# A change to a kernel

A Trainium2 kernel in raw Bass. Each change is traced through the code before it is run; then its result is given, and at the end why.

## The kernel

This version passes the check below. Parts that the changes do not touch are left out, as marked.

~~~python
from contextlib import ExitStack
import numpy as np
import concourse.bass as bass
from concourse import mybir
F32 = mybir.dt.float32
F16 = mybir.dt.float16
I32 = mybir.dt.int32
I16 = mybir.dt.int16
U32 = mybir.dt.uint32
ALU = mybir.AluOpType
ACT = mybir.ActivationFunctionType
AX = mybir.AxisListType
P = 128
N = 1250
D = 512
E = 21250
NT = -(-N // P)
NPAD = NT * P
LAST = N - (NT - 1) * P
FT = D // P
H = 8
NK = 256
HK = H * 8
EPS = 1e-5
SPAN = 2 * P
NS = -(-E // SPAN)
TAIL = E - (NS - 1) * SPAN
# ... lines 28 to 30 left out
EVEN = (NS - 1) // 16 * 16
LAST_EVEN = LAST // 16 * 16
WIN = 32
NW = NPAD // WIN
CODES = NT * WIN
FIXED = 2
KEYS = 2 * (NS + FIXED)
BLOCK = 44
TABLE = 4 * BLOCK
END = 4096
SHIFT = 3584
CHUNKS = [(0, 512), (512, 512), (1024, N - 1024)]
SPANS = [(0, 256), (256, 512), (768, N - 768)]
PARTS = [(c0, n, o) for c0, n in SPANS for o in range(FT)]
# ... lines 45 to 50 stand in the diff
SPARE = P - LAST
HELD = -(-LAST // SPARE)
WIDTH = -(-HK // (HELD + 1))
OWN = HELD * WIDTH
GUESTS = HK - OWN
NG_LAST = OWN // GS
# ... lines 57 to 62 left out
MOST = (NPAD + BINS * (P - 1)) // P
# ... lines 64 to 69 left out
CLEARS = -(-PLACES * ROW // NPAD)
UNITS = [(f, c0, n) for c0, n in CHUNKS for f in range(FT)]
NU = len(UNITS)
class Places:
    def __init__(self, y_stats, y_inv, y_norm, y_copy, y_keep, queries, q_lag, scores, s_lag, m_lag, sums):
# ... lines 75 to 82 left out
        self.match, self.rows, self.index, self.exps, self.softmax = sums + 4, sums + 5, sums + 6, sums + 5, sums + 11
# ... lines 84 to 86 left out
FINAL.codes, FINAL.match, FINAL.rows, FINAL.index = 15, 16, 16, 17
# ... lines 88 to 94 left out
class AfterTile:
    def __init__(self, i):
        self.add, self.stats, self.root, self.inv, self.norm = (9, 10, 11, 14, 15) if i < NT - 1 else (8, 9, 10, 12, 13)
# ... lines 98 to 110 left out
def lay_out(nc, ctx, k):
    def sb(name, cols, dt=F32, rows=P):
        return ctx.enter_context(nc.sbuf_tensor(name, [rows, cols], dt))
    k.AT = sb("AT", NT * NPAD)
    k.x = sb("x", NT * D)
    k.big = sb("big", 16 * 1024)
    k.outT = sb("outT", FT * NPAD)
# ... lines 118 to 130 left out
    k.xw = k.big[:, 0:5120]
    k.xT = k.big[:, 5120:10240]
    k.stage = k.big[:, 10240:11520]
    k.w0 = k.big[:, 12800:14848]
    k.dinvB = k.big[:, 14848:16128]
    k.ones = k.big[:, 16128:16256]
    k.ei = k.big[0:NS, 0:2 * SPAN].bitcast(I32)
    k.ef = k.big[0:NS, 2 * SPAN:4 * SPAN]
    k.code = k.big[0:NS, 4 * SPAN:6 * SPAN]
    k.ov = k.big[0:NS, 3072:3072 + 4 * NW]
    k.em = k.outT[0:NS, 0:2 * SPAN].bitcast(I32)
    k.emf = k.outT[0:NS, 2 * SPAN:4 * SPAN]
    k.dg = k.outT[:, 0:NT * P]
    k.iotaX = k.outT[:, 1280:1280 + P * BLOCK // 2].bitcast(F16).rearrange("p (s c) -> p s c", c=BLOCK)
    k.iotai = k.outT[:, 4096:4096 + CODES].bitcast(I32)
    k.wmean = k.outT[:, 4480:4480 + D]
    def spare(at, n, rows=P):
# ... lines 148 to 166 stand in the diff
    k.wq = k.qk[:, 0:4096]
    k.keys = k.qk[:, 4096:6144]
    k.takes = k.wq[:, 0:P]
    k.hosts = k.wq[:, P:(1 + HELD) * P].rearrange("p (h c) -> p h c", c=P)
    k.both = k.wq[:, (1 + HELD) * P:(1 + 2 * HELD) * P].rearrange("p (h c) -> p h c", c=P)
    k.routes = k.wq[:, (1 + 2 * HELD) * P:(1 + 3 * HELD) * P]
    k.h1 = [k.gt[:, :], k.h1bc[:, 0:D], k.h1bc[:, D:2 * D]]
    k.agg1 = k.outT
    k.w1 = [k.qT[:, 0:D], k.sca[:, 0:D], k.diag[:, 0:D], k.diag[:, D:2 * D]]
    k.zx = [k.AT[:, t * ROW:(t + 1) * ROW] for t in range(NT)]
    k.zxv = k.AT[:, 0:NT * ROW].rearrange("p (t c) -> p t c", c=ROW)
    k.upper = k.y[:, 0:P]
    k.ones1 = k.y[:, P:2 * P]
    k.xb = [k.x[:, r * NPAD:r * NPAD + ROW] for r in range(XR)]
    k.zT = [k.yT, k.gt]
    k.ident = sb("ident", P)
    k.eps = sb("eps", 1)
    k.thr = sb("thr", NT)
    k.thri = sb("thri", NT, I32)
    k.qcol = sb("qcol", 2, rows=NS)
    k.qcoli = sb("qcoli", 1, I32, rows=NS)
    k.iota8 = sb("iota8", 8)
    k.iota8h = sb("iota8h", 8, F16)
# ... lines 190 to 192 left out
    k.mm = sb("mm", 2, rows=NS)
    k.lh = sb("lh", 4, rows=NW)
    k.st = sb("st", 6 * NT)
    k.mv = sb("mv", 2 * NT)
    k.rs = sb("rs", 2 * NT)
    k.pq = sb("pq", 2 * NT)
    k.degout = sb("degout", NT)
    k.deg = sb("deg", 3 * NT)
    k.dsq = sb("dsq", 3 * NT)
    k.dri = sb("dri", 3 * NT)
    k.comb = sb("comb", NT)
# ... lines 204 to 215 left out
    k.topf = sb("topf", 2 * HK, F16)
# ... lines 217 to 219 left out
    k.posf = sb("posf", 2 * HK, F16)
# ... lines 221 to 239 left out
    k.base = piece(432, BINS)
# ... lines 241 to 258 left out
    k.at = piece(832, SLOTS)
    k.ati = piece(852, SLOTS).bitcast(I32)
    def ps(name, cols, dt=F32):
        return ctx.enter_context(nc.psum_tensor(name, [P, cols], dt))
    k.acc = [ps(f"acc{s}", 3 * 512) for s in range(2)]
    k.tr = [ps(f"tr{s}", 512) for s in range(2)]
    k.banks = banks = [k.acc[s][:, b * 512:(b + 1) * 512] for s in range(2) for b in range(3)]
    k.TK = [k.tr[0][:, :], k.tr[1][:, :]]
    k.YT = banks[1]
    k.G = [banks[0], banks[2]]
    k.ZB = banks[0:2]
    k.RK = banks[4:6]
    k.Q = banks[1]
    k.S = k.acc[1][:, 0:1024].rearrange("p (c n) -> p c n", c=2)
    k.slot = [k.big[:, s * 1024:(s + 1) * 1024] for s in range(16)]
    k.slot += [k.AT[:, NT * NPAD // 2 + s * 1024:NT * NPAD // 2 + (s + 1) * 1024] for s in range(RING * GS - 16)]
    k.few = k.AT[:, 0:NT * NPAD // 2].bitcast(I16)
    k.few0 = k.wide[:, 0:NPAD // 2].bitcast(I16)
    k.Y = [banks[2], banks[5]]
    k.O = [k.tr[0][:, :], k.tr[1][:, :]]
    k.Yh = [banks[3], banks[4], banks[5], banks[1]]
    k.RT = banks[1]
    k.gather_psum = banks[1][:, 0:OWN]
    k.weight_psum = banks[1][:, 128:128 + OWN]
    k.early = [k.tr[0][:, :], k.tr[1][:, :], banks[2], banks[0]]
    k.S1 = [banks[0][:, 0:NK], banks[5][:, 0:NK]]
def program(nc, x_d, xt_d, src_d, dst_d, w0t_d, par_d, wq_d, keys_d, wdu_d, w1_d, b1_d, we_d, out_d):
    k = Net()
    with ExitStack() as ctx:
        k.nc = nc
        lay_out(nc, ctx, k)
        def sem(name):
            return ctx.enter_context(nc.semaphore(name))
        k.consts = sem("consts")
        k.iota_made = sem("iota_made")
        k.iota_ready = sem("iota_ready")
        k.pads_made = sem("pads_made")
# ... lines 296 to 299 left out
        k.x_in = sem("x_in")
        k.xt_in = [sem(f"xt_in{c}") for c in range(len(CHUNKS))]
        k.w_in = sem("w_in")
        k.par_in = sem("par_in")
        k.wq_in = sem("wq_in")
        k.keys_in = sem("keys_in")
        k.b1_in = sem("b1_in")
        k.finished = sem("finished")
        k.rounds_ready = sem("rounds_ready")
        k.xb_ready = sem("xb_ready")
# ... lines 310 to 316 stand in the diff
        k.indeg_psum = sem("indeg_psum")
        k.table_ready = sem("table_ready")
# ... lines 319 to 327 stand in the diff
        k.edgeT_done = sem("edgeT_done")
        k.lowT_ready = sem("lowT_ready")
# ... lines 330 to 336 stand in the diff
        k.at_done = sem("at_done")
        k.degs_ready = sem("degs_ready")
        k.degsq_ready = sem("degsq_ready")
        k.dego_ready = sem("dego_ready")
        k.degosq_ready = sem("degosq_ready")
        k.dg_ready = sem("dg_ready")
        k.dinvB_psum = sem("dinvB_psum")
# ... lines 344 to 417 left out
        block = ctx.enter_context(nc.Block())
# ... lines 419 to 433 left out
def sync_program(sp, k):
    sp.wait_ge(k.edges_pre, 1)
    full, even = (NS - 1) * SPAN, EVEN * SPAN
    for c, d in enumerate((k.dst_d, k.src_d)):
        cols = slice(c * SPAN, (c + 1) * SPAN)
        sp.dma_start(k.ei[0:EVEN, cols], d[0:even].rearrange("(q n) -> q n", n=SPAN)).then_inc(k.edges_in, 16)
    for c, d in enumerate((k.dst_d, k.src_d)):
        cols = slice(c * SPAN, (c + 1) * SPAN)
        sp.dma_start(k.ei[EVEN:NS - 1, cols], d[even:full].rearrange("(q n) -> q n", n=SPAN)).then_inc(k.edges_in, 16)
# ... lines 443 to 446 left out
    xT, xt_d = k.xT.rearrange("p (f n) -> p f n", n=NPAD), k.xt_d.rearrange("(f p) n -> p f n", p=P)
# ... lines 448 to 450 left out
    sp.dma_start(k.x[:, 0:(NT - 1) * D].rearrange("p (t d) -> p t d", d=D),
                 k.x_d[0:(NT - 1) * P, :].rearrange("(t p) d -> p t d", p=P)).then_inc(k.x_in, 16)
    sp.dma_start(k.x[0:LAST_EVEN, (NT - 1) * D:NT * D], k.x_d[(NT - 1) * P:(NT - 1) * P + LAST_EVEN, :]).then_inc(k.x_in, 16)
    sp.dma_start(k.x[LAST_EVEN:LAST, (NT - 1) * D:NT * D], k.x_d[(NT - 1) * P + LAST_EVEN:N, :]).then_inc(k.x_in, 16)
    sp.dma_start(k.par[:, :], k.par_d).then_inc(k.par_in, 16)
    sp.wait_ge(k.stage_zero, 1)
    zeros = k.zs_d.rearrange("(p t) c -> p (t c)", p=P)
    for c0 in range(0, PLACES * ROW, NPAD):
        n = min(NPAD, PLACES * ROW - c0)
        sp.dma_start(zeros[:, c0:c0 + n], k.stage[:, 0:n]).then_inc(k.cleared, 16)
    sp.wait_ge(k.acc_ready, NW)
# ... lines 462 to 467 left out
    for f in range(FT):
        sp.dma_start(k.w1[f], k.w1_d[f * P:(f + 1) * P, :]).then_inc(k.w1_in, 16)
# ... lines 470 to 494 left out
        sp.wait_ge(k.stored[r], landed[0 if r < XR // 2 else 1])
        sp.sem_inc(k.finished, 1)
def pool_program(pool, k):
    pool.memset(k.ei, NO_NODE).then_inc(k.edges_pre, 1)
    pool.iota(k.iotai, pattern=[[1, CODES]], base=0, channel_multiplier=0).then_inc(k.iota_made, 1)
    pool.iota(k.thr32i, pattern=[[WIN, NW]], base=0, channel_multiplier=0)
# ... lines 501 to 507 stand in the diff
    pool.iota(k.iota8i[:, :], pattern=[[1, 8]], base=0, channel_multiplier=0)
    pool.drain()
    pool.tensor_copy(k.thr32, k.thr32i)
    pool.tensor_scalar(k.qcol[:, 0:1], k.qcoli[:, :], -FAR, None, ALU.add)
    pool.tensor_scalar(k.qcol[:, 1:2], k.qcoli[:, :], 1.0, None, ALU.add)
    pool.affine_select(out=k.ident[:, :], in_=k.ident[:, :], compare_op=ALU.not_equal, fill=1.0, base=0,
# ... lines 514 to 522 stand in the diff
    pool.tensor_copy(k.iota8[:, :], k.iota8i[:, :])
# ... lines 524 to 530 stand in the diff
    pool.memset(k.xT.rearrange("p (f n) -> p f n", n=NPAD)[:, :, N:NPAD], 0.0)
    pool.tensor_scalar(k.bins[:, :], k.iota8[:, 0:BINS - 1], 0.5, -1.5, ALU.mult, ALU.add)
# ... lines 533 to 542 stand in the diff
    pool.drain().then_inc(k.dg_ready, 1)
    def loops(t):
        return k.AT[:, t * NPAD + t * P:t * NPAD + (t + 1) * P]
    for t in range(NT):
        pool.wait_ge(k.at_done, (t + 1) * (P // WIN))
        pool.tensor_tensor(loops(t), loops(t), k.ident[:, :], ALU.add).then_inc(k.loops_done, 1)
    pool.wait_ge(k.sums_done, 1)
    for t in range(NT):
# ... lines 551 to 554 left out
        pool.tensor_tensor(loops(t), loops(t), k.ident[:, :], ALU.subtract)
        pool.drain()
        pool.tensor_copy(k.few[:, t * NPAD:(t + 1) * NPAD] if t else k.few0, k.AT[:, t * NPAD:(t + 1) * NPAD])
        pool.drain()
    pool.tensor_copy(k.few[:, 0:NPAD], k.few0)
# ... lines 560 to 580 left out
    pool.iota(k.iotasi, pattern=[[1, SLOTS]], base=0, channel_multiplier=0)
    pool.iota(k.ids, pattern=[[P, NT]], base=0, channel_multiplier=1)
    pool.drain()
    pool.affine_select(out=k.upper, in_=k.upper, compare_op=ALU.is_ge, fill=1.0, base=0,
                       pattern=[[-1, P]], channel_multiplier=1)
# ... lines 586 to 593 left out
    pool.tensor_scalar(k.zxv[:, :, 2 * D:ROW], k.ids.unsqueeze(2), -1.0, ID0, ALU.mult, ALU.add)
# ... lines 595 to 623 left out
def rows_of(eng, k, w):
    word = eng.value_load(k.bnd[0:1, w:w + 1], min_val=END, max_val=(NS * NW + 1) * END - 1)
    return eng.snap(word >> 12), eng.snap((word & (END - 1)) - SHIFT)
def column(eng, k, value, most):
    return k.nc.s_assert_within(eng.snap(value), 0, most,
                                skip_runtime_bounds_check_because="low <= row < NS, the looped row at most FIXED after it")
def XW_BANK(k, t):
    return k.banks[(3, 4, 5, 2)[t % 4]]
def act_program(act, k):
    copy = ACT.Copy
    act.wait_ge(k.iota_made, 1)
    act.activation(k.iota, k.iotai, copy)
    act.activation(k.iotaX, k.iotai[:, 0:P].unsqueeze(2).to_broadcast([P, P, BLOCK]), copy).then_inc(k.iota_ready, 1)
    def codes_of(table, bank):
# ... lines 638 to 647 stand in the diff
    def keep_counts(w):
        at = k.AT[:, :].rearrange("p (j c) -> p j c", c=NPAD)
# ... lines 650 to 682 stand in the diff
        biased(EARLY + o)
        act.wait_ge(k.bnvar_ready, o + 1)
        act.activation(k.bsd[:, o:o + 1], k.bmv[:, FT + o:FT + o + 1], ACT.Sqrt,
                       bias=k.eps[:, :]).then_inc(k.bnsd_ready, 1)
        act.wait_ge(k.bn_ready, o + 1)
    def gelu(o, i0, i1):
        piece = k.outT[:, o * NPAD + i0 * P:o * NPAD + i1 * P]
        act.activation(piece, piece, ACT.Gelu, bias=k.bsc[:, FT + o:FT + o + 1],
                       scale=k.bsc[:, o:o + 1]).then_inc(k.gelu_done, 1)
    for o in range(FT - 1):
        out_row(o)
        gelu(o, 0, NT)
        if o == 0:
            act.wait_ge(k.dego_ready, 1)
            act.activation(k.dsq[:, 2 * NT:3 * NT], k.deg[:, 2 * NT:3 * NT], ACT.Sqrt).then_inc(k.degosq_ready, 1)
# ... lines 698 to 701 left out
    def y_root(i):
        act.wait_ge(k.yvar_ready, i + 1)
        act.activation(k.tsd[:, 0:1], k.tmv[:, 2:3], ACT.Sqrt, bias=k.eps[:, :]).then_inc(k.ysd_ready, 1)
    def x_root(i):
        act.wait_ge(k.xvar_ready, i + 1)
        act.activation(k.tsd[:, 1:2], k.tmv[:, 3:4], ACT.Sqrt, bias=k.eps[:, :]).then_inc(k.xsd_ready, 1)
    def copy_yT(i):
        act.wait_ge(k.yt_ready, i + 1)
        act.activation(k.yT[:, :], k.YT, copy).then_inc(k.yT_done, 1)
    def y_norm(i):
        act.wait_ge(k.yco_ready, i + 1)
        act.activation(k.y[:, :], k.x[:, i * D:(i + 1) * D], ACT.Identity, bias=k.yco[:, i % 2 * 2 + 1:i % 2 * 2 + 2],
                       scale=k.yco[:, i % 2 * 2:i % 2 * 2 + 1]).then_inc(k.y_ready, 1)
    def keep_y(i):
        if i >= 2:
            act.wait_ge(k.inner_ready, (i - 1) * NG)
        elif i:
# ... lines 719 to 721 left out
        act.activation(k.Y[i % 2], k.x[:, i * D:(i + 1) * D], ACT.Identity, bias=k.yco[:, i % 2 * 2 + 1:i % 2 * 2 + 2],
                       scale=k.yco[:, i % 2 * 2:i % 2 * 2 + 1]).then_inc(k.y_kept, 1)
    def tables():
        own = k.ident[:, 0:LAST]
        guests = k.ident[:, 0:HELD * SPARE].rearrange("p (h c) -> p h c", c=SPARE)
        act.wait_ge(k.q_ready, 4 * NT)
        act.activation(k.takes[:, 0:LAST], own, copy)
        act.activation(k.takes[:, LAST:P], k.ident[:, LAST:P], copy, scale=0.0)
        act.activation(k.hosts[:, :, 0:LAST], own.unsqueeze(1).to_broadcast([P, HELD, LAST]), copy, scale=0.0)
        act.activation(k.hosts[:, :, LAST:P], guests, copy)
        act.activation(k.both[:, :, 0:LAST], own.unsqueeze(1).to_broadcast([P, HELD, LAST]), copy)
        act.activation(k.both[:, :, LAST:P], guests, copy).then_inc(k.tables_ready, 1)
    def keep_routes():
        act.wait_ge(k.routes_psum, 1)
        act.activation(k.routes, k.RT, copy).then_inc(k.routes_ready, 1)
    def copy_q(i, c):
# ... lines 738 to 740 left out
        for h in (2 * c, 2 * c + 1):
            act.activation(k.qT[:, (h % 4) * P:(h % 4 + 1) * P], k.Q[:, (h % 4) * P:(h % 4 + 1) * P], ACT.Identity,
                           bias=k.par[:, 4 * FT + h:4 * FT + h + 1]).then_inc(k.qT_done, 1)
    def copy_scores(i, h):
# ... lines 745 to 747 left out
        act.activation(k.sc[h % 2].rearrange("p (c n) -> p c n", c=2), k.S[:, :, 0:NK], copy).then_inc(k.sc_ready, 1)
# ... lines 749 to 756 left out
    def x_norm(i):
# ... lines 758 to 760 left out
        act.activation(k.h1[i % 3], k.x[:, i * D:(i + 1) * D], ACT.Identity, bias=k.hco[:, 1:2],
                       scale=k.hco[:, 0:1]).then_inc(k.ht_ready, 1)
# ... lines 763 to 780 left out
    def tile(i):
        for g in range(groups_of(i)):
# ... lines 783 to 799 left out
            for s in range(GS):
                j = g * GS + s
                c = (n % DB) * GS + s
                to = k.ident[:, :] if i < NT - 1 else k.routes[:, j // WIDTH * P:(j // WIDTH + 1) * P]
                ins = act.activation(k.diag[:, c * P:(c + 1) * P], to, ACT.Relu,
                                     scale=k.inner[:, j:j + 1])
            ins.then_inc(k.diag_ready, 1)
    def first_scores(h):
# ... lines 808 to 810 left out
        act.activation(k.sc[h // 2 % 2].rearrange("p (c n) -> p c n", c=2), k.S[:, :, 0:NK], copy).then_inc(k.sc_ready, 1)
# ... lines 812 to 827 left out
    with act.Fori(0, NT) as t:
        act.wait_ge(k.var4_ready, t + 1)
        act.activation(k.rs[:, bass.ds(t, 1)], k.mv[:, bass.ds(t + NT, 1)], ACT.Sqrt,
                       bias=k.eps[:, :]).then_inc(k.sd4_ready, 1)
    def copy_zT(m, par):
        act.wait_ge(k.zt_ready, m + 1)
        act.activation(k.zT[par][:, :], k.ZB[par], copy).then_inc(k.zT_done, 1)
# ... lines 835 to 839 left out
            copy_zT(q * XR + r, r % 2)
    with act.Fori(full, rounds) as q:
        for r in range(XR // 2):
            copy_zT(q * XR + r, r % 2)
def dve_program(dve, k):
# ... lines 845 to 869 stand in the diff
    dve.tensor_scalar(a, k.thr32[0:NS, :], k.mm[:, 1:2], None, ALU.is_le)
# ... lines 871 to 891 stand in the diff
    dve.tensor_reduce(hi, k.acc[0][0:NW, NS:2 * NS], AX.X, ALU.max)
    dve.drain()
    dve.tensor_scalar(pos, hi, 0.0, None, ALU.is_gt)
    dve.drain()
    dve.tensor_tensor(lo, lo, pos, ALU.mult)
    dve.drain()
    dve.tensor_tensor(ln, hi, lo, ALU.subtract)
# ... lines 899 to 920 stand in the diff
                                        ALU.subtract, ALU.is_equal)
            ins.then_inc(k.fixed_ready, 1)
        with dve.Fori(first, end) as row:
            col = column(dve, k, (row + shift) * 2, 2 * (NS - 1))
            dve.wait_ge(k.looped_used, row + 1)
            for c in range(2):
# ... lines 927 to 933 stand in the diff
        if p == 0:
            dve.wait_ge(k.dinvB_ready, 2)
        dve.tensor_tensor(k.outT[:, o * NPAD + c0:o * NPAD + c0 + n], k.banks[2 + p % 4][:, 0:n], k.dinvB[:, c0:c0 + n],
                          ALU.mult).then_inc(k.scaled, 1)
    def part_stats(p):
        c0, n, o = PARTS[p]
# ... lines 940 to 960 stand in the diff
    dve.tensor_tensor(k.comb[:, :], k.rs[:, NT:2 * NT], k.dri[:, 0:NT], ALU.mult)
# ... lines 962 to 969 stand in the diff
            part_stats(PART_AFTER[w - 4])
    def out_degrees(t0, t1):
        dve.tensor_reduce(k.degout[:, t0:t1], k.AT[:, t0 * NPAD:t1 * NPAD].rearrange("p (j c) -> p j c", c=NPAD), AX.X, ALU.add)
    def residual(t):
        tile = k.x[:, t * D:(t + 1) * D]
        dve.tensor_scalar(tile, tile, k.pq[:, t:t + 1], k.pq[:, NT + t:NT + t + 1], ALU.mult, ALU.subtract)
    bmv = k.bmv[:, :].rearrange("p (c o) -> p o c", c=2)
    def norm_row(o):
# ... lines 978 to 981 left out
        dve.tensor_scalar(k.bnm[:, o:o + 1], k.bmv[:, o:o + 1], -1.0, None, ALU.mult)
# ... lines 983 to 985 left out
        dve.tensor_tensor(k.bsc[:, o:o + 1], k.bsd[:, o:o + 1], k.par[:, FT + o:FT + o + 1], ALU.mult)
        dve.drain()
        dve.scalar_tensor_tensor(k.bsc[:, FT + o:FT + o + 1], k.bnm[:, o:o + 1], k.bsc[:, o:o + 1],
                                 k.par[:, 2 * FT + o:2 * FT + o + 1], ALU.mult, ALU.add)
        dve.drain().then_inc(k.bn_ready, 1)
    dve.memset(k.outT[:, :].rearrange("p (o c) -> p o c", c=NPAD)[:, :, N:NPAD], 0.0)
    dve.wait_ge(k.loops_done, NT)
    dve.wait_ge(k.par_in, 16)
# ... lines 994 to 997 left out
    dve.tensor_scalar(k.deg[:, 2 * NT:3 * NT], k.degout[:, :], -1.0, 1.0, ALU.add, ALU.max)
# ... lines 999 to 1008 left out
    dve.reciprocal(k.dri[:, 2 * NT:3 * NT], k.dsq[:, 2 * NT:3 * NT])
# ... lines 1010 to 1023 left out
    def y_inv(i):
# ... lines 1025 to 1028 left out
        dve.scalar_tensor_tensor(k.yco[:, i % 2 * 2 + 1:i % 2 * 2 + 2], k.tmv[:, 0:1], -1.0, inv, ALU.mult,
                                 ALU.mult).then_inc(k.yco_ready, 1)
# ... lines 1031 to 1039 left out
    def x_inv(i):
# ... lines 1041 to 1045 left out
        dve.scalar_tensor_tensor(k.hco[:, 1:2], k.tmv[:, 1:2], -1.0, k.hco[:, 0:1], ALU.mult,
                                 ALU.mult).then_inc(k.hco_ready, 1)
    def add_unit(n):
        f, c0, cols = UNITS[n % NU]
# ... lines 1050 to 1081 left out
    def codes():
        dve.drain()
        best = k.best[:, :].rearrange("p (h a) -> p h a", a=8)
        dve.tensor_tensor(k.sm[:, :].rearrange("p (h a) -> p h a", a=8), best,
                          best[:, :, 0:1].to_broadcast([P, H, 8]), ALU.subtract).then_inc(k.exp_in, 1)
# ... lines 1087 to 1095 left out
    def rows():
# ... lines 1097 to 1100 left out
    def index(i):
# ... lines 1102 to 1104 left out
        if i < NT - 1:
            dve.scalar_tensor_tensor(k.idx[i % 2][:, :], k.iab[:, 0:HK], float(NK), k.iab[:, HK:2 * HK],
                                     ALU.mult, ALU.add).then_inc(k.idx_ready, 1)
        else:
            dve.scalar_tensor_tensor(k.iab[:, 0:HK], k.iab[:, 0:HK], float(NK), k.iab[:, HK:2 * HK],
                                     ALU.mult, ALU.add).then_inc(k.rows_known, 1)
# ... lines 1111 to 1154 left out
    def tile(i):
        for g in range(groups_of(i)):
# ... lines 1157 to 1178 left out
            for s in range(GS):
                j = g * GS + s
                row = k.slot[r * GS + s][:, 0:D]
                ins = dve.tensor_tensor_reduce(
                    out=row, in0=row, in1=k.Y[i % 2] if i < NT - 1 else k.Yh[j // WIDTH],
                    scale=k.prob[:, (i % 2) * HK + j:(i % 2) * HK + j + 1], scalar=0.0, op0=ALU.mult, op1=ALU.add,
# ... lines 1185 to 1205 left out
    def first_half(b):
        hh = H // 2
        at, n = b * hh * 8, hh * 8
# ... lines 1209 to 1215 left out
        rows_of = k.topf[:, 2 * at:2 * (at + n)]
# ... lines 1217 to 1242 left out
        dve.scalar_tensor_tensor(k.idx[0][:, heads], k.iab[:, 2 * at:2 * at + n], float(NK),
                                 k.iab[:, 2 * at + n:2 * (at + n)], ALU.mult, ALU.add).then_inc(k.idx_ready, 1)
# ... lines 1245 to 1255 left out
    dve.tensor_tensor(k.sm[:, :].rearrange("p (h a) -> p h a", a=8), sums_of,
                      sums_of[:, :, 0:1].to_broadcast([P, H, 8]), ALU.subtract).then_inc(k.exp_in, 1)
# ... lines 1258 to 1281 left out
    def binned(a, b, firsts):
# ... lines 1283 to 1288 left out
        dve.tensor_tensor(k.sel.rearrange("p (t b) -> p t b", t=NT)[:, a:b, :],
                          k.iota8[:, :].unsqueeze(1).to_broadcast([P, b - a, BINS]),
                          k.mem[:, a:b].unsqueeze(2).to_broadcast([P, b - a, BINS]), ALU.is_equal).then_inc(k.sel_ready, 1)
# ... lines 1292 to 1310 left out
    for t in range(NT):
# ... lines 1312 to 1315 left out
        dve.scalar_tensor_tensor(k.zx[t][:, D:2 * D], k.tr[t % 2][:, :], k.dri[:, NT + t:NT + t + 1],
                                 k.x[:, t * D:(t + 1) * D], ALU.mult, ALU.add).then_inc(k.x3_done, 1)
# ... lines 1318 to 1328 left out
        dve.bn_aggr(mv[:, t, :], k.st[:, 6 * t:6 * t + 6]).then_inc(k.var4_ready, 1)
# ... lines 1330 to 1342 left out
    dve.tensor_tensor(cmp_, k.RK[1][:, 0:BINS].unsqueeze(2).to_broadcast([P, BINS, NT]),
                      k.thr[:, :].unsqueeze(1).to_broadcast([P, BINS, NT]), ALU.is_gt)
    dve.drain()
    dve.tensor_reduce(k.tiles, cmp_, AX.X, ALU.add)
    dve.drain()
    lt8 = k.lt8.rearrange("p (a b) -> p a b", a=BINS)
    dve.tensor_tensor(lt8, lt8, k.tiles.unsqueeze(1).to_broadcast([P, BINS, BINS]), ALU.mult)
    dve.drain()
    dve.tensor_reduce(k.base, lt8, AX.X, ALU.add)
    dve.drain()
    cmps = k.cmps.rearrange("p (m b) -> p m b", m=SLOTS)
    dve.tensor_tensor(cmps, k.base.unsqueeze(1).to_broadcast([P, SLOTS, BINS]),
                      k.iotas.unsqueeze(2).to_broadcast([P, SLOTS, BINS]), ALU.is_le)
    dve.drain()
    dve.tensor_reduce(k.binf, cmps, AX.X, ALU.add)
    dve.drain()
    dve.tensor_tensor(cmps, cmps, k.base.unsqueeze(1).to_broadcast([P, SLOTS, BINS]), ALU.mult)
    dve.tensor_scalar(k.bini, k.binf, -1.0, None, ALU.add)
    dve.scalar_tensor_tensor(k.at, k.binf, float(NT), k.iotas, ALU.mult, ALU.add)
    dve.drain()
    dve.tensor_reduce(k.begins, cmps, AX.X, ALU.max)
    dve.drain()
    dve.scalar_tensor_tensor(k.ati, k.at, -float(NT), k.begins, ALU.add, ALU.subtract)
    dve.drain().then_inc(k.places_ready, 1)
    dve.tensor_tensor(k.used, k.base[:, BINS - 1:BINS], k.tiles[:, BINS - 1:BINS], ALU.add)
    dve.drain()
    dve.tensor_scalar(k.less, k.used, -float(XR // 2), None, ALU.add)
    dve.drain()
    dve.tensor_scalar(k.begun, k.iota8[:, 0:ROUNDS], float(XR), k.less, ALU.mult, ALU.is_lt)
    dve.drain()
    dve.tensor_reduce(k.fullf, k.begun, AX.X, ALU.add)
# ... lines 1374 to 1378 left out
    def finish(m, r):
        dve.wait_ge(k.e_ready, m + 1)
        dve.tensor_scalar(k.oid[r], k.xb[r][:, 2 * D:ROW], -1.0, ID0, ALU.mult, ALU.add)
        dve.tensor_tensor(k.xb[r][:, D:2 * D], k.xb[r][:, D:2 * D], k.tr[r % 2][:, :], ALU.add)
# ... lines 1383 to 1392 left out
def pe_program(pe, k):
    ident = k.ident[:, :]
    pe.wait_ge(k.consts, 1)
    def flip_codes(bank, codes):
        for b in range(2):
            ins = pe.transpose(bank[:, b * NS:(b + 1) * NS], codes[:, b * P:(b + 1) * P],
# ... lines 1399 to 1410 stand in the diff
    ins.then_inc(k.lowT_ready, 1)
    pe.wait_ge(k.w_in, 16)
    for f in range(FT):
        ins = pe.matmul(k.banks[2], k.ones, k.w0[:, f * D:(f + 1) * D], start=(f == 0), stop=(f == FT - 1))
# ... lines 1415 to 1437 stand in the diff
        hs = k.hs.rearrange("p (t q) -> p q t", q=P // WIN)
        for q in range(P // WIN):
# ... lines 1440 to 1466 stand in the diff
                            start=True, stop=True)
        ins.then_inc(k.dinvB_psum, 1)
    def part(p):
        c0, n, o = PARTS[p]
# ... lines 1471 to 1477 stand in the diff
            ins = pe.matmul(k.banks[2 + p % 4][:, 0:n], k.xw[:, t * D + o * P:t * D + (o + 1) * P],
                            k.AT[:, t * NPAD + c0:t * NPAD + c0 + n], start=(t == 0), stop=(t == NT - 1))
            if p == len(PARTS) - 1 and t < NT - 1:
# ... lines 1481 to 1501 stand in the diff
        if w == 7:
            pe.wait_ge(k.dinvB_ready, 1)
            spread_roots(range(8, NT))
        if w in PART_AFTER:
            part(PART_AFTER[w])
    for p in range(EARLY, len(PARTS)):
        part(p)
    def flip_gelu(i, bank, rows):
        for o in rows:
            ins = pe.transpose(bank[:, o * P:(o + 1) * P], k.outT[:, o * NPAD + i * P:o * NPAD + (i + 1) * P], ident)
# ... lines 1512 to 1518 left out
    def flip_y(i):
        pe.wait_ge(k.y_ready, i + 1)
        for f in range(FT):
            ins = pe.transpose(k.YT[:, f * P:(f + 1) * P], k.y[:, f * P:(f + 1) * P], ident)
# ... lines 1523 to 1533 left out
    def scores(i, h):
# ... lines 1535 to 1537 left out
        for c in range(2):
            half = slice(64 * c, 64 * c + 64)
# ... lines 1540 to 1542 left out
    def unit(n):
        f, c0, cols = UNITS[n % NU]
# ... lines 1545 to 1552 left out
        for s, j in enumerate(tiles):
            at = (q % 2) * 1024 + s * 512
            ins = pe.matmul(k.G[n % 2 if n >= TWO_BANKS else 0][:, 0:cols], k.h1[j % 3][:, f * P:(f + 1) * P],
# ... lines 1556 to 1569 left out
    def host_rows():
        rows = k.iab[:, 0:HK]
# ... lines 1572 to 1605 left out
    def tile(i):
        for g in range(groups_of(i)):
# ... lines 1608 to 1615 left out
            for s in range(GS):
                row = k.slot[(n % RING) * GS + s][:, D:2 * D]
# ... lines 1618 to 1667 left out
    def last_ranks():
        n = len(BATCHES) - 1
        a, b = BATCHES[n]
        before = k.cnt[:, a * BINS:(a + 1) * BINS]
# ... lines 1672 to 1677 left out
        pe.matmul(k.RK[0][:, a * BINS:b * BINS].rearrange("p (t b) -> p t b", b=BINS), k.ones1,
                  before.unsqueeze(1).to_broadcast([P, b - a, BINS]), start=False, stop=True).then_inc(k.rank_psum, 1)
# ... lines 1680 to 1726 left out
def kernel(**inputs):
# ... lines 1728 to 1730 left out
    def cols(v):
# ... lines 1732 to 1750 left out
~~~

## The check

Each version is built for the chip and then run in the instruction-level simulator with its race detector on. The run must end, and the outputs must be finite and agree with the reference within bounds. A version can fail by a data race, a semaphore race, a deadlock, NaN or inf, wrong values, a read of memory that it has not written, or a refusal by the build. The simulator fills memory that was never written with NaN and refuses most reads of bytes that still belong to an earlier tile.

## Change 1, to the kernel above

~~~diff
--- before.py
+++ after.py
@@ -45,6 +45,8 @@
 PART_AFTER = {9: 0, 13: 1, 17: 2, 21: 3, 25: 4, 28: 5, 31: 6, 34: 7}
 EARLY = len(PART_AFTER)
 TILES_OF = [2, 6, NT]
+ORDER = ["x0", "x1", "w0", "x2", "w1", "x3", "x4", "hist", "x5", "degs", "w2", "x6", "w3", "x7", "w4", "x8", "w5", "x9"]
+LATE = 7
 GS = 2
 NG = HK // GS
 RING = 11
@@ -148,19 +150,22 @@
         return k.big[0:rows, 11520 + at:11520 + at + n]
     k.key = spare(0, KEYS)
     k.iota = spare(172, CODES // 2).bitcast(F16)
-    k.zero = spare(332, P // 2).bitcast(F16)
     k.hi16 = spare(396, TABLE // 2).bitcast(F16)
     k.lo16 = spare(484, TABLE // 2).bitcast(F16)
     k.src16 = spare(572, TABLE // 2).bitcast(F16)
     k.thr32 = spare(660, NW)
     k.thr32i = spare(700, NW).bitcast(I32)
     k.lt = spare(740, NW, NW)
-    k.hs = spare(780, NW, WIN)
+    k.hs = spare(780, NW)
     k.bnd = spare(820, NW, 1).bitcast(I32)
-    k.move = spare(860, 7 * WIN, WIN)
+    k.move = spare(860, 7 * WIN)
+    k.mask = spare(1084, 4)
     k.table = k.front[:, :].bitcast(F16).rearrange("p (s c) -> p s c", c=TABLE)
-    k.lo_hot = k.AT[:, 0:WIN * TABLE // 2].bitcast(F16).rearrange("p (s c) -> p s c", c=TABLE)
-    k.hi_hot = k.AT[:, WIN * TABLE // 2:(WIN + NW) * TABLE // 2].bitcast(F16).rearrange("p (s c) -> p s c", c=TABLE)
+    def kept_clear(j, n):
+        return k.AT[:, j * NPAD + 2 * WIN:j * NPAD + 2 * WIN + n]
+    k.lo_hot = [kept_clear(b, WIN * BLOCK // 2).bitcast(F16).rearrange("p (g s c) -> p g s c", s=WIN, c=4) for b in range(4)]
+    k.hi_hot = [kept_clear(4 + b, NW * BLOCK // 2).bitcast(F16).rearrange("p (s c) -> p s c", c=BLOCK) for b in range(4)]
+    k.prod = kept_clear(8, 4 * NW)
     hots = k.back[:, :].bitcast(F16)
     k.fixed = [[hots[:, (2 * FIXED * b + c) * CODES:(2 * FIXED * b + c + 1) * CODES] for c in range(2 * FIXED)] for b in range(2)]
     k.looped = [hots[:, (4 * FIXED + c) * CODES:(4 * FIXED + c + 1) * CODES] for c in range(2)]
@@ -310,7 +315,8 @@
         k.codes_ready = sem("codes_ready")
         k.wsum_psum = sem("wsum_psum")
         k.wmean_ready = sem("wmean_ready")
-        k.wc_ready = sem("wc_ready")
+        k.wc_pool = sem("wc_pool")
+        k.wc_dve = sem("wc_dve")
         k.hist_ready = sem("hist_ready")
         k.hist_psum = sem("hist_psum")
         k.hs_ready = sem("hs_ready")
@@ -319,9 +325,9 @@
         k.coef_ready = sem("coef_ready")
         k.xw_psum = sem("xw_psum")
         k.xw_kept = sem("xw_kept")
+        k.xw_ready = sem("xw_ready")
         k.loops_done = sem("loops_done")
         k.sums_done = sem("sums_done")
-        k.ov_done = sem("ov_done")
         k.stats0 = sem("stats0")
         k.sd0_ready = sem("sd0_ready")
         k.edgeT_ready = sem("edgeT_ready")
@@ -330,7 +336,6 @@
         k.row_ready = sem("row_ready")
         k.bounds_ready = sem("bounds_ready")
         k.fixed_ready = sem("fixed_ready")
-        k.fixed_used = sem("fixed_used")
         k.looped_ready = sem("looped_ready")
         k.looped_used = sem("looped_used")
         k.acc_ready = sem("acc_ready")
@@ -501,7 +506,7 @@
     pool.iota(k.qcoli[:, :], pattern=[[0, 1]], base=0, channel_multiplier=1)
     pool.memset(k.ident[:, :], 0.0)
     pool.memset(k.lt, 0.0)
-    pool.memset(k.move, 0.0)
+    pool.memset(k.move, 1.0)
     pool.memset(k.ones, 1.0)
     pool.memset(k.eps[:, :], EPS)
     pool.iota(k.thri[:, :], pattern=[[P, NT]], base=0, channel_multiplier=0)
@@ -514,9 +519,11 @@
                        pattern=[[-1, P]], channel_multiplier=1)
     pool.affine_select(out=k.lt, in_=k.lt, compare_op=ALU.is_gt, fill=float(END), base=0,
                        pattern=[[-1, NW]], channel_multiplier=1)
-    pool.affine_select(out=k.move, in_=k.move, compare_op=ALU.not_equal, fill=1.0, base=3 * WIN,
-                       pattern=[[-1, 7 * WIN]], channel_multiplier=1)
+    pool.affine_select(out=k.move, in_=k.move, compare_op=ALU.is_ge, fill=0.0, base=12 * WIN,
+                       pattern=[[-4, 7 * WIN]], channel_multiplier=1)
     pool.drain()
+    pool.affine_select(out=k.move, in_=k.move, compare_op=ALU.is_ge, fill=0.0, base=3 - 12 * WIN,
+                       pattern=[[4, 7 * WIN]], channel_multiplier=-1)
     pool.affine_select(out=k.lt, in_=k.lt, compare_op=ALU.is_ge, fill=float(END - 1), base=0,
                        pattern=[[-1, NW]], channel_multiplier=1)
     pool.tensor_copy(k.thr[:, :], k.thri[:, :])
@@ -524,7 +531,6 @@
     pool.tensor_copy(k.iota8h[:, :], k.iota8i[:, :])
     pool.drain().then_inc(k.consts, 1)
     pool.memset(k.x[:, (NT - 1) * D:NT * D], 0.0).then_inc(k.xpad, 1)
-    pool.memset(k.zero, 0.0)
     pool.memset(k.key[:, 2 * NS:KEYS], NOWHERE)
     for codes in (k.hi16, k.lo16, k.src16):
         pool.memset(codes[:, 2 * NS:TABLE], float(P))
@@ -533,10 +539,9 @@
     pool.drain().then_inc(k.pads_made, 1)
     pool.memset(k.stage, 0.0).then_inc(k.stage_zero, 1)
     pool.wait_ge(k.wmean_ready, 1)
-    for f in range(FT):
+    for f in range(FT // 2):
         rows = k.w0[:, f * D:(f + 1) * D]
-        pool.tensor_tensor(rows, rows, k.wmean, ALU.subtract)
-    pool.drain().then_inc(k.wc_ready, 1)
+        pool.tensor_tensor(rows, rows, k.wmean, ALU.subtract).then_inc(k.wc_pool, 1)
     pool.wait_ge(k.coef_ready, 1)
     for t in range(NT):
         pool.tensor_scalar(k.dg[:, t * P:(t + 1) * P], k.ident[:, :], k.dri[:, t:t + 1], None, ALU.mult)
@@ -638,10 +643,10 @@
         return act.activation(table[:, 0:2 * NS].rearrange("p (q b) -> p b q", b=2),
                               bank[:, 0:2 * NS].rearrange("p (b q) -> p b q", b=2), copy).then_inc(k.edgeT_done, 1)
     act.wait_ge(k.edgeT_ready, 1)
+    codes_of(k.src16, k.banks[4])
     codes_of(k.lo16, k.tr[1])
+    act.wait_ge(k.edgeT_ready, 2)
     codes_of(k.hi16, k.tr[0])
-    act.wait_ge(k.edgeT_ready, 2)
-    codes_of(k.src16, k.banks[4])
     codes_of(k.key, k.banks[5])
     act.wait_ge(k.wsum_psum, 1)
     act.activation(k.wmean, k.banks[2], copy, scale=1.0 / D).then_inc(k.wmean_ready, 1)
@@ -650,33 +655,49 @@
         act.wait_ge(k.acc_ready, w + 1)
         act.activation(at[:, :, w * WIN:(w + 1) * WIN], k.banks[w % 2][:, 0:CODES].rearrange("p (j c) -> p j c", c=WIN),
                        copy).then_inc(k.at_done, 1)
+    def xw(t):
+        return k.xw[:, t * D:(t + 1) * D]
     def keep_xw(t):
         act.wait_ge(k.xw_psum, t + 1)
-        act.activation(k.xw[:, t * D:(t + 1) * D], XW_BANK(k, t), copy, scale=k.comb[:, t:t + 1]).then_inc(k.xw_kept, 1)
+        if t < LATE:
+            act.activation(xw(t), XW_BANK(k, t), copy).then_inc(k.xw_kept, 1)
+        else:
+            act.activation(xw(t), XW_BANK(k, t), copy, scale=k.comb[:, t:t + 1]).then_inc(k.xw_ready, 1)
+    def scale_early():
+        act.wait_ge(k.coef_ready, 1)
+        for t in range(LATE):
+            act.activation(xw(t), xw(t), copy, scale=k.comb[:, t:t + 1]).then_inc(k.xw_ready, 1)
     def biased(p):
         c0, n, o = PARTS[p]
         piece = k.outT[:, o * NPAD + c0:o * NPAD + c0 + n]
         act.wait_ge(k.scaled, p + 1)
         act.activation(piece, piece, ACT.Identity, bias=k.par[:, o:o + 1]).then_inc(k.outT_done, 1)
-    act.wait_ge(k.degs_ready, 1)
-    act.activation(k.dsq[:, 0:2 * NT], k.deg[:, 0:2 * NT], ACT.Sqrt).then_inc(k.degsq_ready, 1)
-    act.wait_ge(k.stats0, 1)
-    act.activation(k.rs[:, 0:NT], k.mv[:, NT:2 * NT], ACT.Sqrt, bias=k.eps[:, :]).then_inc(k.sd0_ready, 1)
-    act.wait_ge(k.par_in, 16)
-    act.wait_ge(k.coef_ready, 1)
-    kept_after = {0: [1, 2], 1: [3], 2: [4], 3: [5], 4: [6], 5: [7], 6: [8, 9]}
-    keep_xw(0)
-    for w in range(NW):
-        keep_counts(w)
-        for t in kept_after.get(w, []):
-            keep_xw(t)
-        if w == 7:
-            act.wait_ge(k.dinvB_psum, 1)
+    def roots():
+        act.wait_ge(k.degs_ready, 1)
+        act.activation(k.dsq[:, 0:2 * NT], k.deg[:, 0:2 * NT], ACT.Sqrt).then_inc(k.degsq_ready, 1)
+        act.wait_ge(k.stats0, 1)
+        act.activation(k.rs[:, 0:NT], k.mv[:, NT:2 * NT], ACT.Sqrt, bias=k.eps[:, :]).then_inc(k.sd0_ready, 1)
+    def spread(n):
+        act.wait_ge(k.dinvB_psum, n)
+        if n == 1:
             act.activation(k.dinvB[:, 0:512], k.tr[0][:, :], copy)
             act.activation(k.dinvB[:, 512:1024], k.tr[1][:, :], copy).then_inc(k.dinvB_ready, 1)
-        if w == 8:
-            act.wait_ge(k.dinvB_psum, 2)
+        else:
             act.activation(k.dinvB[:, 1024:NPAD], k.tr[0][:, 0:NPAD - 1024], copy).then_inc(k.dinvB_ready, 1)
+    for name in ORDER:
+        if name == "x6":
+            roots()
+        if name == "x7":
+            scale_early()
+        if name[0] == "x":
+            keep_xw(int(name[1:]))
+        if name[0] == "w":
+            keep_counts(int(name[1:]))
+    act.wait_ge(k.par_in, 16)
+    for w in range(6, NW):
+        keep_counts(w)
+        if w in (7, 8):
+            spread(w - 6)
         if w - 2 in PART_AFTER:
             biased(PART_AFTER[w - 2])
     def out_row(o):
@@ -845,25 +866,21 @@
     def stats(tile, t):
         dve.bn_stats(k.st[:, 6 * t:6 * t + 6], tile)
     dve.wait_ge(k.edges_in, 96)
-    dve.tensor_copy(k.ef, k.ei)
+    dve.tensor_scalar(k.em[:, SPAN:2 * SPAN], k.ei[:, SPAN:2 * SPAN], P - 1, None, ALU.bitwise_and)
     dve.tensor_scalar(k.em[:, 0:SPAN], k.ei[:, 0:SPAN], WIN - 1, None, ALU.bitwise_and)
-    dve.tensor_scalar(k.em[:, SPAN:2 * SPAN], k.ei[:, SPAN:2 * SPAN], P - 1, None, ALU.bitwise_and)
     dve.drain()
     ed, es = k.ef[:, 0:SPAN], k.ef[:, SPAN:2 * SPAN]
     md, ms = k.emf[:, 0:SPAN], k.emf[:, SPAN:2 * SPAN]
     key, hi_ = k.code[:, 0:SPAN], k.code[:, SPAN:2 * SPAN]
     dve.tensor_copy(k.emf, k.em)
+    dve.drain().then_inc(k.codes_ready, 1)
+    dve.tensor_copy(k.ef, k.ei)
+    dve.drain()
     dve.tensor_reduce(k.mm[:, 0:1], ed, AX.X, ALU.min)
     dve.tensor_reduce(k.mm[:, 1:2], ed, AX.X, ALU.max)
     dve.drain()
     dve.tensor_tensor(ed, ed, md, ALU.subtract)
     dve.tensor_tensor(es, es, ms, ALU.subtract)
-    dve.drain()
-    dve.tensor_scalar(hi_, ed, 1.0 / WIN, None, ALU.mult)
-    dve.scalar_tensor_tensor(key, ed, float(NT), md, ALU.mult, ALU.add)
-    dve.drain().then_inc(k.codes_ready, 1)
-    dve.scalar_tensor_tensor(key, es, float(WIN) / P, key, ALU.mult, ALU.add)
-    dve.drain().then_inc(k.codes_ready, 1)
     dve.wait_ge(k.consts, 1)
     a, b = k.ov[:, 0:NW], k.ov[:, NW:2 * NW]
     low, high = k.ov[:, 2 * NW:3 * NW], k.ov[:, 3 * NW:4 * NW]
@@ -871,21 +888,32 @@
     dve.tensor_scalar(b, k.thr32[0:NS, :], float(WIN), k.mm[:, 0:1], ALU.add, ALU.is_gt)
     dve.drain()
     dve.tensor_tensor(a, a, b, ALU.mult)
+    dve.tensor_scalar(hi_, ed, 1.0 / WIN, None, ALU.mult)
+    dve.scalar_tensor_tensor(key, ed, float(NT), md, ALU.mult, ALU.add)
     dve.drain()
     dve.tensor_scalar(low, a, k.qcol[:, 0:1], FAR, ALU.mult, ALU.add)
     dve.tensor_scalar(high, a, k.qcol[:, 1:2], None, ALU.mult)
-    dve.drain().then_inc(k.ov_done, 1)
+    dve.scalar_tensor_tensor(key, es, float(WIN) / P, key, ALU.mult, ALU.add)
+    dve.drain().then_inc(k.codes_ready, 1)
+    dve.tensor_reduce(k.mask, k.ident[:, :].rearrange("p (s c) -> p c s", c=4), AX.X, ALU.add)
     def one_hots(out, codes, n, block):
         cols = slice(block * BLOCK, (block + 1) * BLOCK)
         return dve.tensor_tensor(out[:, 0:n, cols], codes[:, cols].unsqueeze(1).to_broadcast([P, n, BLOCK]),
                                  k.iotaX[:, 0:n, :], ALU.is_equal)
-    dve.wait_ge(k.iota_ready, 1)
-    dve.wait_ge(k.pads_made, 1)
-    dve.wait_ge(k.edgeT_done, 2)
-    for block in range(4):
-        one_hots(k.lo_hot, k.lo16, WIN, block)
-        one_hots(k.hi_hot, k.hi16, NW, block)
-        dve.drain().then_inc(k.hist_ready, 1)
+    def histogram_hots():
+        dve.wait_ge(k.edgeT_done, 4)
+        for block in range(4):
+            cols = slice(block * BLOCK, (block + 1) * BLOCK)
+            dve.tensor_tensor(k.lo_hot[block].rearrange("p g s c -> p s g c"),
+                              k.lo16[:, cols].rearrange("p (g c) -> p g c", c=4).unsqueeze(1).to_broadcast([P, WIN, BLOCK // 4, 4]),
+                              k.iotaX[:, 0:WIN, :].rearrange("p s (g c) -> p s g c", c=4), ALU.is_equal)
+            dve.tensor_tensor(k.hi_hot[block], k.hi16[:, cols].unsqueeze(1).to_broadcast([P, NW, BLOCK]),
+                              k.iotaX[:, 0:NW, :], ALU.is_equal)
+            dve.drain().then_inc(k.hist_ready, 1)
+    def centered(f):
+        dve.wait_ge(k.wmean_ready, 1)
+        rows = k.w0[:, f * D:(f + 1) * D]
+        dve.tensor_tensor(rows, rows, k.wmean, ALU.subtract).then_inc(k.wc_dve, 1)
     dve.wait_ge(k.lowT_ready, 1)
     lo, hi, ln, pos = (k.lh[:, c:c + 1] for c in range(4))
     dve.tensor_reduce(lo, k.acc[0][0:NW, 0:NS], AX.X, ALU.min)
@@ -899,22 +927,27 @@
     dve.drain()
     dve.tensor_scalar(ln, ln, -float(FIXED), 1.0, ALU.add, ALU.max)
     dve.drain().then_inc(k.bounds_ready, 1)
-    dve.wait_ge(k.edgeT_done, 4)
-    for block in range(4):
-        one_hots(k.table, k.src16, P, block)
+    dve.wait_ge(k.iota_ready, 1)
+    dve.wait_ge(k.pads_made, 1)
+    dve.wait_ge(k.edgeT_done, 1)
+    one_hots(k.table, k.src16, P, 0)
+    one_hots(k.table, k.src16, P, 1)
+    for f in range(FT // 2, FT):
+        centered(f)
+    one_hots(k.table, k.src16, P, 2)
+    one_hots(k.table, k.src16, P, 3)
     dve.wait_ge(k.row_ready, 1)
     dve.tensor_scalar(k.bnd, k.banks[1][0:1, 0:NW], float(SHIFT), None, ALU.add)
     dve.drain().then_inc(k.table_ready, 1)
-    dve.wait_ge(k.hist_psum, 1)
-    dve.tensor_copy(k.hs, k.tr[0][0:WIN, 0:NW])
-    dve.drain().then_inc(k.hs_ready, 1)
+    dve.wait_ge(k.edgeT_done, 4)
     mv = k.mv[:, :].rearrange("p (c t) -> p t c", c=2)
-    def marks(w, first):
-        end, shift = rows_of(dve, k, w)
+    def marks(w, at):
+        first, (end, shift) = at
         base = column(dve, k, (first + shift) * 2, 2 * (NS - 1))
+        ahead = rows_of(dve, k, w + 1) if w + 1 < NW else None
         for row in range(FIXED):
             if w >= 2 and row == 0:
-                dve.wait_ge(k.fixed_used, w - 1)
+                dve.wait_ge(k.acc_ready, w - 1)
             for c in range(2):
                 ins = dve.tensor_scalar(k.fixed[w % 2][2 * row + c], k.iota,
                                         k.key[:, 2 * row + c:KEYS][:, bass.ds(base, 1)], -float(CODES * w),
@@ -927,7 +960,7 @@
                 ins = dve.tensor_scalar(k.looped[c], k.iota, k.key[:, 2 * FIXED + c:KEYS][:, bass.ds(col, 1)],
                                         -float(CODES * w), ALU.subtract, ALU.is_equal)
             ins.then_inc(k.looped_ready, 1)
-        return end
+        return end, ahead
     def scaled_part(p):
         c0, n, o = PARTS[p]
         dve.wait_ge(k.agg_ready, p + 1)
@@ -940,21 +973,32 @@
         c = p // FT
         dve.wait_ge(k.outT_done, p + 1)
         dve.bn_stats(k.bst[:, (o * 3 + c) * 6:(o * 3 + c + 1) * 6], k.outT[:, o * NPAD + c0:o * NPAD + c0 + n])
-    first = marks(0, 0)
+    at = marks(0, (0, rows_of(dve, k, 0)))
+    at = marks(1, at)
+    histogram_hots()
+    at = marks(2, at)
+    dve.wait_ge(k.x_in, 48)
+    for t in range(NT // 2):
+        stats(k.x[:, t * D:(t + 1) * D], t)
+    dve.wait_ge(k.hist_psum, 1)
+    prod = k.prod.rearrange("p (h c) -> p h c", c=4)
+    dve.tensor_tensor(prod, k.tr[0][:, 0:4 * NW].rearrange("p (h c) -> p h c", c=4),
+                      k.mask.unsqueeze(1).to_broadcast([P, NW, 4]), ALU.mult)
+    dve.drain()
+    dve.tensor_reduce(k.hs, prod, AX.X, ALU.add)
+    dve.drain().then_inc(k.hs_ready, 1)
+    for t in range(NT // 2, NT):
+        stats(k.x[:, t * D:(t + 1) * D], t)
     dve.wait_ge(k.indeg_psum, 1)
     dve.tensor_scalar(k.deg[:, 0:NT], k.tr[1][:, 0:NT], 1.0, None, ALU.add)
     dve.tensor_scalar(k.deg[:, NT:2 * NT], k.tr[1][:, 0:NT], 1.0, None, ALU.max)
     dve.drain().then_inc(k.degs_ready, 1)
-    dve.wait_ge(k.x_in, 48)
-    for t in range(NT):
-        stats(k.x[:, t * D:(t + 1) * D], t)
-    dve.drain()
     for t in range(NT):
         dve.bn_aggr(mv[:, t, :], k.st[:, 6 * t:6 * t + 6])
     dve.drain().then_inc(k.stats0, 1)
+    at = marks(3, at)
     dve.wait_ge(k.degsq_ready, 1)
     dve.reciprocal(k.dri[:, 0:2 * NT], k.dsq[:, 0:2 * NT])
-    first = marks(1, first)
     dve.wait_ge(k.sd0_ready, 1)
     dve.reciprocal(k.rs[:, NT:2 * NT], k.rs[:, 0:NT])
     dve.drain()
@@ -962,8 +1006,8 @@
     dve.drain().then_inc(k.coef_ready, 1)
     dve.tensor_scalar(k.pq[:, 0:NT], k.rs[:, NT:2 * NT], 1.0, None, ALU.add)
     dve.tensor_tensor(k.pq[:, NT:2 * NT], k.rs[:, NT:2 * NT], k.mv[:, 0:NT], ALU.mult)
-    for w in range(2, NW):
-        first = marks(w, first)
+    for w in range(4, NW):
+        at = marks(w, at)
         if w - 2 in PART_AFTER:
             scaled_part(PART_AFTER[w - 2])
         if w - 4 in PART_AFTER:
@@ -1399,12 +1443,11 @@
                                k.ident[0:NS, 0:NS])
         return ins
     pe.wait_ge(k.codes_ready, 1)
-    flip_codes(k.tr[1], k.emf[:, 0:SPAN])
-    flip_codes(k.tr[0], k.code[:, SPAN:2 * SPAN]).then_inc(k.edgeT_ready, 1)
     flip_codes(k.banks[4], k.emf[:, SPAN:2 * SPAN])
+    flip_codes(k.tr[1], k.emf[:, 0:SPAN]).then_inc(k.edgeT_ready, 1)
     pe.wait_ge(k.codes_ready, 2)
+    flip_codes(k.tr[0], k.code[:, SPAN:2 * SPAN])
     flip_codes(k.banks[5], k.code[:, 0:SPAN]).then_inc(k.edgeT_ready, 1)
-    pe.wait_ge(k.ov_done, 1)
     for c in range(2):
         ins = pe.transpose(k.acc[0][0:NW, c * NS:(c + 1) * NS], k.ov[:, (2 + c) * NW:(3 + c) * NW],
                            k.ident[0:NS, 0:NS])
@@ -1415,23 +1458,27 @@
     ins.then_inc(k.wsum_psum, 1)
     def weighted(t):
         if t == 0:
-            pe.wait_ge(k.wc_ready, 1)
             pe.wait_ge(k.pads_made, 1)
+            pe.wait_ge(k.edgeT_done, 4)
         pe.wait_ge(k.xt_in[t // 4], 16)
         if t >= 4:
             pe.wait_ge(k.xw_kept, t - 3)
         for f in range(FT):
+            if t == 0 and f < FT // 2:
+                pe.wait_ge(k.wc_pool, f + 1)
+            elif t == 0:
+                pe.wait_ge(k.wc_dve, f - FT // 2 + 1)
             ins = pe.matmul(XW_BANK(k, t), k.xT[:, f * NPAD + t * P:f * NPAD + (t + 1) * P], k.w0[:, f * D:(f + 1) * D],
                             start=(f == 0), stop=(f == FT - 1))
         ins.then_inc(k.xw_psum, 1)
     def histogram():
-        for col in range(2 * NS):
+        for col in range(0, 2 * NS, 4):
             if col % BLOCK == 0:
                 pe.wait_ge(k.hist_ready, col // BLOCK + 1)
-                if col == 0:
-                    pe.wait_ge(k.edgeT_done, 4)
-            ins = pe.matmul(k.tr[0][0:WIN, 0:NW], k.lo_hot[:, :, col], k.hi_hot[:, :, col],
-                            start=(col == 0), stop=(col == 2 * NS - 1))
+            block, at_ = col // BLOCK, col % BLOCK
+            ins = pe.matmul(k.tr[0][:, 0:4 * NW], k.lo_hot[block][:, at_ // 4].rearrange("p s c -> p (s c)"),
+                            k.hi_hot[block][:, :, at_:at_ + 4],
+                            start=(col == 0), stop=(col == 2 * NS - 4))
         ins.then_inc(k.hist_psum, 1)
     def in_degrees():
         pe.wait_ge(k.hs_ready, 1)
@@ -1440,27 +1487,29 @@
             ins = pe.matmul(k.tr[1][:, 0:NT], k.move[:, (3 - q) * WIN:(3 - q) * WIN + P], hs[:, q, :],
                             start=(q == 0), stop=(q == P // WIN - 1))
         ins.then_inc(k.indeg_psum, 1)
-    def chunk(w, col, b, hots, begin):
+    def chunk(w, col, b, hots, begin, end):
         return pe.matmul(k.banks[w % 2][:, 0:CODES], k.table[:, :, b:TABLE][:, :, bass.ds(col, 1)].rearrange("p s c -> p (s c)"),
-                         hots, start=begin, stop=False)
-    def window(w, first):
-        end, shift = rows_of(pe, k, w)
+                         hots, start=begin, stop=end)
+    def window(w, at):
+        first, (end, shift) = at
         base = column(pe, k, (first + shift) * 2, 2 * (NS - 1))
+        ahead = rows_of(pe, k, w + 1) if w + 1 < NW else None
         if w >= 2:
             pe.wait_ge(k.at_done, w - 1)
-        for row in range(FIXED):
-            pe.wait_ge(k.fixed_ready, FIXED * w + row + 1)
-            for c in range(2):
-                ins = chunk(w, base, 2 * row + c, k.fixed[w % 2][2 * row + c], row == 0 and c == 0)
-        ins.then_inc(k.fixed_used, 1)
+        pe.wait_ge(k.fixed_ready, FIXED * w + 1)
+        for c in range(2):
+            chunk(w, base, c, k.fixed[w % 2][c], c == 0, False)
         with pe.Fori(first, end) as row:
             col = column(pe, k, (row + shift) * 2, 2 * (NS - 1))
             pe.wait_ge(k.looped_ready, row + 1)
             for c in range(2):
-                ins = chunk(w, col, 2 * FIXED + c, k.looped[c], False)
+                ins = chunk(w, col, 2 * FIXED + c, k.looped[c], False, False)
             ins.then_inc(k.looped_used, 1)
-        pe.matmul(k.banks[w % 2][:, 0:1], k.zero[:, 0:P], k.zero[:, 0:1], start=False, stop=True).then_inc(k.acc_ready, 1)
-        return end
+        pe.wait_ge(k.fixed_ready, FIXED * w + FIXED)
+        for c in range(2):
+            ins = chunk(w, base, 2 + c, k.fixed[w % 2][2 + c], False, c == 1)
+        ins.then_inc(k.acc_ready, 1)
+        return end, ahead
     def spread_roots(tiles):
         for t in tiles:
             ins = pe.matmul(k.tr[t // 4 % 2][:, (t % 4) * P:(t % 4 + 1) * P], k.ones, k.dg[:, t * P:(t + 1) * P],
@@ -1471,7 +1520,7 @@
         if o == 0:
             pe.wait_ge(k.loops_done, TILES_OF[p // FT])
         if p == 0:
-            pe.wait_ge(k.xw_kept, NT)
+            pe.wait_ge(k.xw_ready, NT)
         if p >= 4:
             pe.wait_ge(k.scaled, p - 3)
         for t in range(NT):
@@ -1481,21 +1530,24 @@
                 ins.then_inc(k.at_free, 1)
         ins.then_inc(k.agg_ready, 1)
     pe.sem_inc(k.looped_used, 1)
-    weighted(0)
     pe.wait_ge(k.bounds_ready, 1)
     pe.matmul(k.banks[1][0:1, 0:NW], k.lh[:, 0:1], k.ident[0:NW, 0:NW], start=True, stop=False)
     pe.matmul(k.banks[1][0:1, 0:NW], k.lh[:, 2:3], k.lt, start=False, stop=True).then_inc(k.row_ready, 1)
-    histogram()
-    weighted(1)
-    weighted(2)
-    in_degrees()
-    weighted(3)
-    pe.wait_ge(k.table_ready, 1)
-    first = 0
-    for w in range(NW):
-        first = window(w, first)
-        if w + 4 < NT:
-            weighted(w + 4)
+    at = None
+    for name in ORDER:
+        if name[0] == "x":
+            weighted(int(name[1:]))
+        elif name[0] == "w":
+            if name == "w0":
+                pe.wait_ge(k.table_ready, 1)
+                at = 0, rows_of(pe, k, 0)
+            at = window(int(name[1:]), at)
+        elif name == "hist":
+            histogram()
+        else:
+            in_degrees()
+    for w in range(6, NW):
+        at = window(w, at)
         if w == 6:
             pe.wait_ge(k.dg_ready, 1)
             spread_roots(range(8))
~~~

### Trace

1. Hunks in order.
- ORDER and LATE=7 are added.
- `k.zero` goes. `hs` and `move` widen to 128 rows, and `mask` is added. The one-hots move into AT through `kept_clear`, along with `prod`.
- Semaphores: `wc_ready` splits into `wc_pool` and `wc_dve`, `xw_ready` is added, `ov_done` and `fixed_used` go.
- Pool: `move` is built by two selects, and only half of w0 is centred.
- ACT: the code copies are reordered, `xw` is kept unscaled for t<7 and scaled in place later, and the loop follows ORDER.
- DVE: code order, table order, centring of f=2,3, histogram through a mask, `marks` with lookahead.
- PE: flips reordered, histogram four columns at a time, windows close on a fixed row, ORDER.

2. Sizes. NS=84, 2*NS=168, NW=40, BLOCK=44, NPAD=1280. `move` takes 860..1084 and `mask` 1084..1088 of a 1280-column spare. `lo_hot` needs 704 columns from 64, ending at 768. `hi_hot` needs 880, ending at 944. Both stay inside one 1280-column tile.

3. Do the hots collide with `keep_counts`? Windows 0 and 1 write columns 0..63 of each tile, and `kept_clear` starts at 64. Window 2 writes 64..95, but ACT waits `acc_ready` 3, and PE issues w2 after "hist" and "degs". `prod` is read before `hs_ready`, which in_degrees waits for. That closes it.

4. Histogram arithmetic. The columns run 0, 4, ..., 164; block 3 starts at 132, and stop falls at 164 = 2*NS-4. The stationary operand is [128, 32*4] and the moving one [128, 40, 4], 160 columns in one bank. `lo_hot` is written through s, g, c with strides 4, 128, 1, which is three free dims. The result at row 4s+c, column (h, c') is wanted where c=c'; `mask[p,c]` sums `ident[p,4s+c]`, which is 1 iff p%4=c. The selects leave `move[p,col]`=1 iff 0 <= p-4(col-96) <= 3, so col=96+p//4. With slice start (3-q)*32 the output row is s+32q, as needed. DVE reads only one PSUM input. The values are right.

5. Flips and codes. `codes_ready` 1 follows the drain after emf. `codes_ready` 2 follows the drain after key, low and high, so the removed `ov_done` is covered. hi_ and key read ed after the drain behind the subtraction, and the second key operation follows another drain. ACT copies src16 first, so `edgeT_done` 1 is enough for the table. The histogram and `marks` wait for 4.

6. Does `xw` overwrite live bytes of `big`? xw(0..2) cover ei, ef and code, and xw(6) covers ov. weighted(0) waits `edgeT_done` 4, after every reader of ei, ef and code. ov is read by PE transposes ahead of weighted(6). Safe.

7. XW banks (3,4,5,2). t=9 waits `xw_kept` 6, and the count reaches 7. Part 0 waits `xw_ready` 10 = 7+3. banks[2] is released by wmean, and banks 4 and 5 by `edgeT_done` 4. The counts agree.

8. Centring. Pool increments on f=0,1 and DVE on f=2,3; PE waits f+1 and f-1 on separate semaphores. DVE reaches `centered` after bounds_ready, and PE passes bounds and row before x0, so there is no cycle.

9. Does `marks(2)` deadlock? DVE runs it before hist_psum and hs, while PE runs w2 after in_degrees, which waits `hs_ready`. A second looped row in window 2 would need PE to consume the first, and PE would be stuck. With destinations ordered and about 544 edges per window, window 2 covers edges 1088..1631, rows 4, 5, 6: three rows, two fixed and one looped. That row waits only for window 1's rows. The ordering of the input is not printed; FIXED=2 fits three-row windows. This is a residual risk.

10. Windows. The fixed buffers are reused after `acc_ready` w-1, which is window w-2 finished. start sits on the first chunk and stop on the last. The values loaded ahead give (first, (end, shift)) correctly. PE w4 waits at_done 3, from ACT's w2. ACT's "x7" waits coef_ready, which DVE gives after marks(3); marks(3) needs PE w3, which waits only at_done 2. No cycle.

11. DVE statistics. The dropped drain before bn_aggr is replaced by the one carrying `degs_ready`. dri and rs still have a drain before comb.

12. `scale_early` is an ACT instruction reading what ACT wrote: `act.activation(xw(t), xw(t), copy, scale=k.comb[:, t:t + 1])`. Is the earlier write ordered? The gate is `act.wait_ge(k.coef_ready, 1)`. coef_ready follows DVE's wait on sd0_ready, raised by `roots()`. In ORDER, "x6" runs `roots()` first, then `keep_xw(6)`. So for t=0..5 the write precedes the sd0_ready increment on ACT's FIFO, and the round trip returns through coef_ready.

13. For t=6 the write comes after `roots()`. Its increment raises `xw_kept` to 7, and the largest wait on that is 6 (t=9). keep_counts(3) raises at_done to 4, waited for by Pool's loops and PE's w5, neither of which feeds coef_ready. marks(3) needs acc_ready 2 and looped rows, which also do not include keep_xw(6). No semaphore therefore separates the write of xw(6) from its in-place read on ACT; only queue order and seven intervening instructions do. The Trainium skill's VectorE page says the pipeline flush does not make same-engine read-after-write safe, and that AWS's compiler treats such a pair as needing a semaphore. For ScalarE it states a strict FIFO, not visibility. The printed DVE and Pool code drains or waits before dependent reads, and ACT's other dependent pairs have a covering wait.

14. Weighing. The histogram algebra, banks, counts and buffer lifetimes hold. The riskiest place is xw(6), written by `keep_xw(6)` and read by `scale_early` with no wait covering it; a detector that requires a wait or drain on the same engine reports it. The second risk is the marks(2) cycle, which depends on the data. The forecast is a data race on xw(6), with a real chance that queue order is accepted and the version passes.

Verdict before the run: it fails with a data race (chance of passing: 50 in 100).

### Result

The version failed with a data race.

~~~text
RaceCondition: Single-core race (core 0)
READ(big) without proper synchronization with prior op WRITE(big) which is Activation instruction #19, but this READ is only synchronized with Activation instructions through #18.
Prior Instruction I-2939 : ACT Activation wait:S[xw_psum]>=7 out=[dt.float32@big_set+3072:[[16384, 128], [1, 512]]] in=[dt.float32@acc1_set+1024:[[1536, 128], [1, 512]], 0, 1, 0] func=ActivationFunctionType.Copy  update:S[xw_kept]++1
Current Instruction I-2949 : ACT Activation out=[dt.float32@big_set+3072:[[16384, 128], [1, 512]]] in=[dt.float32@big_set+3072:[[16384, 128], [1, 512]], 0, dt.float32@comb_set+6:[[10, 128], [1, 1]], 0] func=ActivationFunctionType.Copy  update:S[xw_ready]++1
~~~

## Trying a fix

Step 13 found this fault. The prior I-2939, Activation #19, is `keep_xw(6)`: it waits `xw_psum` 7 and writes `big` at 3072, which is 6*D. I-2949 is `scale_early` at t=6, covered only through #18, the second square root of `roots()`.

~~~diff
--- before.py
+++ after.py
@@ -666,4 +666,5 @@
     def scale_early():
         act.wait_ge(k.coef_ready, 1)
+        act.wait_ge(k.xw_kept, LATE)
         for t in range(LATE):
             act.activation(xw(t), xw(t), copy, scale=k.comb[:, t:t + 1]).then_inc(k.xw_ready, 1)
~~~

All seven unscaled copies raise `xw_kept`, so waiting for LATE=7 covers #19 and every in-place pair. Later copies raise `xw_ready` instead, so no uncounted increment exists. The copies stand before "x7" in ORDER and PE's x6 needs nothing from `scale_early`, so the wait adds no cycle. What remains is the data-dependent cycle of step 9: a second looped row in window 2 would deadlock. That, or a race hidden behind this one, is the smaller likelihood. Chance of passing: 88 in 100.

The patched version passed the check.

The pass confirms that a wait for the completion of `keep_xw(6)` closes the race; the patched version was not run on a chip. The patch cures the fault and keeps the whole change. The scaling of tiles 0 to 5 now also waits for the copy of tile 6. The deadlock that the forecast feared did not occur for this input. The printed code shows no second place to mend.

## Why change 1 failed

A read on ACT of bytes that ACT itself wrote needs a drain after the write, or a wait that descends from that write's completion. The checker applies this rule, and queue order does not meet it. A wait on another engine's semaphore covers ACT only as far as the increment from which that semaphore descends.

Before the change one activation read PSUM and applied `comb`, so ACT did not read `xw` back.

Harm on a chip is not settled. The Trainium skill's VectorE page shows stale same-engine reads between consecutive operations without a semaphore, and says one intervening DVE operation removes them.

The trace in hindsight. The trace gave a data race on xw(6), and the run bore that out. Step 13 decided it, with step 12 separating tiles 0 to 5 from tile 6. Its seven intervening instructions recount correctly: `keep_counts(3)` and six scalings.

Step 10 is false in "marks(3) needs PE w3, which waits only at_done 2". w3 also waits `fixed_ready` 7 and 8 and a `looped_ready` value, all raised by marks(3). With one looped row per window, marks(3) needs `acc_ready` 2, which w1 gives, and `looped_used` 4, which w2 gives. The absence of a cycle stands.

Step 9 rested on unprinted edge order. The patched version keeps the same order of marks(2) and w2 and passed, so the cycle did not occur for this input.

Step 13 left out the VectorE page's remark on one intervening operation. It is false in "For ScalarE it states a strict FIFO, not visibility": that page also reports a stale read on ScalarE, of an accumulator output used as the next operation's `scale`. The forecast is not affected.

Step 1 is false in "The one-hots move into AT": the removed lines already place `k.lo_hot` and `k.hi_hot` in `k.AT`, from column 0 on, so the change only moves them within AT, to columns from 64 on of their tiles. The lifetimes in step 3 are not affected.

To carry over. When a change makes an engine read back what it wrote itself, as a plain ACT copy followed by an in-place ACT scaling does, check for every tile whether its write precedes the increment of that engine from which the later wait descends, and look for a wait or drain covering any tile written after it.
